# A change to a kernel

A Trainium2 kernel in raw Bass for eight cores. Each change is traced through the code before it is run; then its result is given, and at the end why.

## The inputs

From the reference program:

~~~python
kernel_name = 'mk_xattn_ffn_d2_seqx_r8_0dd54a'
~~~

The reference program's inputs, by name, type and shape, before any split over the cores:

~~~text
x: float32 [8, 256, 256]
ctx_2048: float32 [8, 64, 256]
L0_xattn_ln_w: float32 [256]
L0_xattn_ln_b: float32 [256]
L0_xattn_wq: float32 [2048, 256]
L0_xattn_wq_scale: float32 []
L0_xattn_q_in_scale: float32 [256]
L0_xattn_wqx: float32 [2048, 256]
L0_xattn_wqx_scale: float32 []
L0_xattn_qx_in_scale: float32 [256]
L0_xattn_wk: float32 [1024, 256]
L0_xattn_wk_scale: float32 []
L0_xattn_k_in_scale: float32 [256]
L0_xattn_wv: float32 [1024, 256]
L0_xattn_wv_scale: float32 []
L0_xattn_v_in_scale: float32 [256]
L0_xattn_w_kv_x: float32 [2048, 256]
L0_xattn_qln_w: float32 [128]
L0_xattn_qln_b: float32 [128]
L0_xattn_kln_w: float32 [128]
L0_xattn_kln_b: float32 [128]
L0_xattn_qxln_w: float32 [128]
L0_xattn_qxln_b: float32 [128]
L0_xattn_kxln_w: float32 [128]
L0_xattn_kxln_b: float32 [128]
L0_xattn_wproj: float32 [256, 4096]
L0_xattn_proj_w_scale: float32 []
L0_xattn_proj_in_scale: float32 []
L0_xattn_proj_smooth: float32 [4096]
L0_ffn_expert_bias: float32 [8]
L0_ffn_gate_w: float32 [8, 256]
L0_ffn_w1: float32 [8, 128, 256]
L0_ffn_w2: float32 [8, 256, 128]
L0_ffn_w3: float32 [8, 128, 256]
L0_ffn_sw1: float32 [128, 256]
L0_ffn_sw2: float32 [256, 128]
L0_ffn_sw3: float32 [128, 256]
L1_xattn_wq: float32 [256, 256]
L1_xattn_bq: float32 [256]
L1_xattn_wkv: float32 [512, 256]
L1_xattn_bkv: float32 [512]
L1_xattn_wp: float32 [256, 256]
L1_xattn_bp: float32 [256]
L1_ffn_select_weight: float32 [8, 256, 8]
L1_ffn_select_mean_diff: float32 [8, 256]
L1_ffn_imp_center: float32 [8]
L1_ffn_imp_slope: float32 [8]
L1_ffn_lora_update: float32 [8, 256, 8]
L1_ffn_lora_degen: float32 [8, 256, 8]
L1_ffn_bias_w: float32 [8, 256]
L1_ffn_debias_w: float32 [8, 256]
~~~

## The kernel

This version passes the check below. Parts that the changes do not touch are left out, as marked.

~~~python
import concourse.bass as bass
from concourse import mybir
from contextlib import ExitStack
import numpy as np
F32 = mybir.dt.float32
F32R = mybir.dt.float32r
BF16 = mybir.dt.bfloat16
F16 = mybir.dt.float16
U16 = mybir.dt.uint16
U32 = mybir.dt.uint32
ALU = mybir.AluOpType
ACT = mybir.ActivationFunctionType
AX = mybir.AxisListType
CORES = 8
B, S, SC, D, HD = 1, 256, 64, 256, 128
G, NH = 8, 16
KT = D // 128
TT = S // 128
# ... lines 19 to 22 left out
Q_IN, QX_IN, K_IN, V_IN = range(4)
# ... lines 24 to 29 left out
        self.engine, self.semaphore, self.count = engine, semaphore, 0
    def tick(self, instruction):
        self.count += 1
        return instruction.then_inc(self.semaphore, 1)
    def settle(self):
        self.engine.wait_ge(self.semaphore, self.count)
def wait(engine, semaphore, value):
    if value > 0:
        engine.wait_ge(semaphore, value)
# ... lines 39 to 41 left out
def spread(column, shape):
    return column.unsqueeze(2).to_broadcast(shape)
# ... lines 44 to 46 left out
def attention_layer0(nc, sem, sb, early_sb, ps, P, work, w_q, xs_parts, x, ctxT, x1, x1_ready, ident, minus_half,
# ... lines 48 to 50 left out
    KINDS = (K_IN, Q_IN, QX_IN, V_IN)
    K_BANKS, CK_BANK, V_BANK, CV_BANKS = ((2, 3), (6, 7)), 4, 5, (5, 4)
    CHUNK = 512
# ... lines 54 to 84 left out
    pT = sb("pT", [128, 2, TT, S])
# ... lines 86 to 89 left out
    kT, v, qT = (work[:, i * G * S:(i + 1) * G * S] for i in range(3))
# ... lines 91 to 94 left out
    qT = qT.rearrange("p (a b s) -> p a b s", a=2, b=2)
# ... lines 96 to 132 left out
     out_done) = semaphores("scores_done top_ready exp_ready p_ready pT_done pT_ready pv_done y_ready cat_ready out_done")
# ... lines 134 to 147 left out
        for which, loaded in enumerate((w_kx_in, w_vx_in)):
# ... lines 149 to 153 left out
        tick, settle = pool_ticks.tick, pool_ticks.settle
# ... lines 155 to 208 left out
    def scalar(act, beside):
# ... lines 210 to 220 left out
        def context_normalised():
            act.wait_ge(kx_shift_ready, 1)
            act.wait_ge(kx_rstd_ready, 1)
            for j in range(HALF_G):
                cols = slice(j * HD, (j + 1) * HD)
                last = nc.scalar.activation(kx_norm[:, cols], ps_kx[:, cols], ACT.Identity, scale=kx_rstd[:, j:j + 1],
                                            bias=kx_shift[:, j:j + 1])
# ... lines 228 to 232 left out
        def keys_normalised(half):
            act.wait_ge(k_shift_ready, half + 1)
            for j in range(HALF_G):
                at = half * CHUNK + j * HD
                last = nc.scalar.activation(k_norm[:, 0, at:at + HD], ps[:, K_BANKS[half][0], j * HD:(j + 1) * HD],
                                            ACT.Identity, scale=k_rstd[:, half, 0, j:j + 1],
                                            bias=k_shift[:, half, j:j + 1])
# ... lines 240 to 249 left out
        def first_queries_normalised():
            act.wait_ge(q_shift_ready, 1)
            for j in range(4):
                cols = slice(j * HD, (j + 1) * HD)
                last = nc.scalar.activation(q_norm[:, 0, cols], ps_q[:, 0, cols], ACT.Identity,
                                            scale=q_rstd[:, 0, j:j + 1], bias=q_shift[:, j:j + 1])
            last.then_inc(q_norm0_ready, 1)
        def first_queries_out():
            act.wait_ge(qT_done, 1)
            nc.scalar.activation(qT[:, 0, 0, :], ps_q[:, 0, :], ACT.Identity, scale=q_affine[:, 0, 0:1],
                                 bias=q_affine[:, 0, 1:2]).then_inc(qT_ready, 1)
# ... lines 261 to 265 left out
        def queries_out(g):
            for kind in range(2):
                act.wait_ge(qT_done, 2 * g + kind + 1)
                wait(act, scores_done, TT * (2 * g - 2))
                nc.scalar.activation(qT[:, g % 2, kind, :], ps_q[:, kind, :], ACT.Identity,
                                     scale=q_affine[:, kind, 0:1], bias=q_affine[:, kind, 1:2]).then_inc(qT_ready, 1)
# ... lines 272 to 280 left out
        def probabilities_out(i):
            act.wait_ge(pT_done, i + 1)
            wait(act, pv_done, i - 1)
            nc.scalar.activation(pT[:, i % 2], ps_pT, ACT.Copy)
            for t in range(TT):
                keys, rows = slice(t * SC, (t + 1) * SC), slice(t * 128, (t + 1) * 128)
                last = nc.scalar.activation(pxT[keys, i % 2, rows], ps_pxT[keys], ACT.Copy)
            last.then_inc(pT_ready, 1)
        def over_smooth(i):
            act.wait_ge(pv_done, i + 1)
            wait(act, cat_ready, i - 1)
            for part in range(2):
                c = part * NH + i
                last = nc.scalar.activation(y[:, i % 2, part * S:(part + 1) * S], ps_o[i][:, part, :], ACT.Copy,
                                            scale=inv_smooth[:, c:c + 1])
# ... lines 296 to 339 left out
    def vector(dve, beside):
        ticks = Ticks(dve, dve_order)
        tick, settle = ticks.tick, ticks.settle
# ... lines 343 to 414 left out
        def keys_normalised(half):
            for j in range(HALF_G):
                at = half * CHUNK + j * HD
# ... lines 418 to 447 left out
        def first_queries_normalised():
            for j in range(4):
                cols = slice(j * HD, (j + 1) * HD)
# ... lines 451 to 470 left out
        def queries_normalised(g):
            wait(dve, qT_done, 2 * g)
            for j in range(4):
                cols = slice(j * HD, (j + 1) * HD)
# ... lines 475 to 558 left out
    def tensor(pe, beside):
# ... lines 560 to 576 left out
        def context_keys():
            pe.wait_ge(ctx_in, 16)
            pe.wait_ge(w_kx_in, 32)
            for kt in range(KT):
                for c in range(2):
                    last = nc.tensor.matmul(ps[c * SC:(c + 1) * SC, CK_BANK], ctxT[:, kt, 0],
                                            w_kvx[:, 0, c, kt], start=kt == 0, stop=kt == KT - 1,
                                            skip_group_check=True)
# ... lines 585 to 621 left out
        def queries(g):
# ... lines 623 to 626 left out
            for n, t in places if g else sorted(places):
                kind, cols = (Q_IN, QX_IN)[n], slice(n * 2 * HD, (n + 1) * 2 * HD)
# ... lines 629 to 642 left out
        def scores(i):
            g, s = divmod(i, 2)
            pe.wait_ge(qT_ready, 2 * g + 2)
            if i == 0:
                for ready in (kT0_ready, kT1_ready):
                    pe.wait_ge(ready, 1)
                pe.wait_ge(kxT_ready, 1)
            for t in range(TT):
                wait(pe, exp_ready, TT * (i - 1) + t + 1 if i else 0)
                rows = slice(s * S + t * 128, s * S + (t + 1) * 128)
                nc.tensor.matmul(ps_s[:, t, 0:S], qT[:, g % 2, 0, rows], kT[:, g, :], start=True, stop=True)
                nc.tensor.matmul(ps_s[:, t, S:S + SC], qT[:, g % 2, 1, rows], kxT[:, g % HALF_G, g // HALF_G], start=True, stop=True
                                 ).then_inc(scores_done, 1)
        def probabilities_transposed(i):
            s = i % 2
            wait(pe, pT_ready, i)
            if i == 0:
                pe.wait_ge(vx_ready, 2)
            for t in range(TT):
                pe.wait_ge(p_ready, TT * i + t + 1)
                rows = slice(t * 128, (t + 1) * 128)
                for k in range(TT):
                    nc.tensor.transpose(ps_pT[:, k, rows], p[:, s, t, k * 128:(k + 1) * 128], ident[:])
            nc.tensor.transpose(ps_pxT, px[:, s].rearrange("p t s -> p (t s)"), ident[:]).then_inc(pT_done, 1)
        def values_weighted(i):
            g, s = divmod(i, 2)
            cols = slice(g * HD, (g + 1) * HD)
            pe.wait_ge(pT_ready, i + 1)
            if i < NH - 1:
                wait(pe, y_ready, i)
            if i == 0:
                for ready in (v0_ready, v1_ready, kT0_ready, kT1_ready):
                    pe.wait_ge(ready, 2)
            for k in range(TT):
                nc.tensor.matmul(ps_o[i][:, 0, :], v[:, k, cols], pT[:, s, k, :], start=k == 0, stop=k == TT - 1)
            nc.tensor.matmul(ps_o[i][:, 1, :], vx[:, cols], pxT[:, s, :], start=True, stop=True).then_inc(pv_done, 1)
        def projected(i):
# ... lines 680 to 687 left out
            last.then_inc(out_done, 1)
# ... lines 689 to 727 left out
def row_tile_layers(nc, sem, sb, ps, P, work, w_q, xs_parts, ctx2T, x1, x1_ready, ident, minus_half, freed, freed_at,
                    queries_done, queries_done_at, queries_left, queries_left_at, out, out_stored):
    E, HID = 8, 128
    NE = E + 1
    UNITS = TT * NE
    ORDER = (E, *range(E))
    UP_BANKS, HT_BANK, SUM_BANKS, SCORE_BANKS, CHAIN_BANKS = (1, 2, 5), 3, (4, 0), ((6, 5), (1, 2)), (7, 0)
    H, DH = 16, 16
    OT = D // 128
    HPT = H // OT
    PAIRS = H // 2
    HALF = D // OT * SC // DH
    INT_MAX, LEAST, NEAREST = 127.0, 1e-8, 1.5 * 2.0 ** 23
    SOFT_SCALE = 1.0 / float(np.sqrt(DH))
    N, SEL, RANK = 8, 8, 8
    NS, NR = N * SEL, N * RANK
    COLS = NS + N + NR
    BACK = NR + N
    TURN_BANKS, DOT_BANK = (3, 5), 4
    WT_BANKS, SCALES_BANK, KK_BANK, VV_BANK = (0, 1), 7, 5, 6
# ... lines 748 to 751 left out
    p, pT = (work[:, i * TT * H * SC:(i + 1) * TT * H * SC] for i in range(2))
    p = p.rearrange("p (t n) -> p t n", t=TT)
    pT = pT.rearrange("p (t j s) -> p t j s", t=TT, j=PAIRS)
    z, x2, centered, rows, twice, kept, x2_biased, scaled, zT, rowsT = (
        work[:, 2 * TT * H * SC + i * TT * D:2 * TT * H * SC + (i + 1) * TT * D] for i in range(10))
    z, x2, centered, rows, twice, kept, x2_biased, scaled = (
# ... lines 758 to 772 left out
    number = sb("number", [128, E])
# ... lines 774 to 782 left out
    half = sb("half", [128, TT, NE])
# ... lines 784 to 787 left out
    hT = sb("hT", [HID, 2, 128])
    w_raw = sb("w_raw", [128, 2, OT, D])
    w_amax = sb("w_amax", [128, 2, OT])
    w_scale = sb("w_scale", [128, 2, OT])
    w_inv = sb("w_inv", [128, 2, OT])
    wT = sb("wT", [128, 2, KT, D], BF16)
    w_kv = sb("w_kv", [128, KT, 2 * D])
    ones = sb("ones", [128, 128])
    minus_nearest = sb("minus_nearest", [128, 1])
    diag = sb("diag", [128, 2, OT, 128])
# ... lines 798 to 805 stand in the diff
    k_blocks = sb("k_blocks", [128, OT, HPT, SC])
    values = sb("values", [128, D])
    value_mask = sb("value_mask", [128, 2, DH + 1])
    v_blocks = sb("v_blocks", [128, PAIRS, 2, DH + 1])
    x_amax = sb("x_amax", [128, TT])
    x_scale = sb("x_scale", [128, TT])
    x_soft = sb("x_soft", [128, TT])
# ... lines 813 to 819 stand in the diff
    o = sb("o", [128, TT, D])
    o_amax = sb("o_amax", [128, TT])
    o_scale = sb("o_scale", [128, TT])
    o_inv = sb("o_inv", [128, TT])
    oqT = sb("oqT", [128, TT, KT, 128], BF16)
    x3 = sb("x3", [128, TT, D])
# ... lines 826 to 832 stand in the diff
    norm = sb("norm", [128, TT, N])
    sq = sb("sq", [128, TT, NS])
    center_norm = sb("center_norm", [128, TT, N])
    slope_over = sb("slope_over", [128, TT, N])
    f_score = sb("f_score", [128, TT, N])
# ... lines 838 to 851 stand in the diff
     h_ready, hT_done, hT_ready, down_done, x2_ready) = semaphores(
# ... lines 853 to 862 stand in the diff
        "f1_", "var_ready rstd_ready rows_ready rowsT_done rowsT_ready zz_ready dots_done norm_ready sq_ready arg_ready "
        "exp_ready chosen_ready cT_done cT_ready back_done twice_ready result_ready")
    MOE_IN, A1_IN, F1_IN = 16 * 4, 16 * 7, 16 * 5
    def unit(u):
# ... lines 867 to 872 stand in the diff
    def both(row):
        return row.unsqueeze(1).to_broadcast([128, TT, row.shape[1]])
    def pairs(tile):
        return tile.rearrange("p (j a n) -> p j a n", j=PAIRS, a=2)
    def sync(sp):
        def by_rows(name):
            return P[name].rearrange("(t p) n -> p t n", p=128)
        sp.wait_ge(freed, freed_at)
        for dst, src in ((gate_w[:], by_rows("gate_w")), (gate_b[:], P["gate_b"].partition_broadcast(128)),
                         (up[:].rearrange("p e t n -> p (e t n)"), P["up"]),
                         (down[:].rearrange("p e n -> p (e n)"), P["down"])):
            sp.dma_start(dst, src).then_inc(moe_in, 16)
# ... lines 885 to 896 stand in the diff
        sp.wait_ge(out_stored, 16 * TT)
    def gpsimd(pool):
        def constants():
            pool.wait_ge(freed, freed_at)
            nc.gpsimd.iota(number[:], pattern=[[1, E]], base=0, channel_multiplier=0,
                           allow_small_or_imprecise_dtypes=True).then_inc(consts_ready, 1)
            nc.gpsimd.memset(half[:], 0.5).then_inc(consts_ready, 1)
# ... lines 904 to 909 stand in the diff
            pool.wait_ge(masks_made, 2)
            nc.gpsimd.affine_select(out=key_mask[:], in_=key_mask[:], compare_op=ALU.is_ge, fill=0.0, base=0,
                                    pattern=[[-DH, HPT]], channel_multiplier=1).then_inc(masks_made, 1)
            pool.wait_ge(masks_made, 3)
            nc.gpsimd.affine_select(out=key_mask[:], in_=key_mask[:], compare_op=ALU.is_ge, fill=0.0, base=DH - 1,
                                    pattern=[[DH, HPT]], channel_multiplier=-1).then_inc(consts_ready, 1)
            nc.gpsimd.affine_select(out=value_mask[:, 0, :], in_=value_mask[:, 0, :], compare_op=ALU.is_ge, fill=0.0,
                                    base=SC - 1, pattern=[[0, DH + 1]], channel_multiplier=-1
                                    ).then_inc(consts_ready, 1)
            nc.gpsimd.affine_select(out=value_mask[:, 1, :], in_=value_mask[:, 1, :], compare_op=ALU.is_ge, fill=0.0,
                                    base=-SC, pattern=[[0, DH + 1]], channel_multiplier=1).then_inc(consts_ready, 1)
        def key_blocks():
            pool.wait_ge(kk_ready, 1)
            pool.wait_ge(consts_ready, 8)
            for ot in range(OT):
                last = nc.gpsimd.tensor_tensor(k_blocks[:, ot], keysT[:, ot:ot + 1].to_broadcast([128, HPT, SC]),
                                               spread(key_mask[:], [128, HPT, SC]), ALU.mult)
            last.then_inc(k_blocks_ready, 1)
        def inverse_deviation(layer, t, var_ready, ready):
            pool.wait_ge(var_ready, t + 1)
            nc.gpsimd.tensor_tensor(rstd[:, layer, t:t + 1], mv[:, layer, t, 1:2], minus_half[:, 0:1], ALU.pow
                                    ).then_inc(ready, 1)
        def biased(t):
            pool.wait_ge(x2_ready, t + 1)
# ... lines 934 to 940 stand in the diff
                constants()
            if step == 1:
# ... lines 943 to 945 left out
        def up_highs():
            pool.wait_ge(queries_done, TT * UP_HIGH_GROUPS)
            nc.gpsimd.dma_start(all_up_high, P["up"]).then_inc(up_high_in, 16)
# ... lines 949 to 961 left out
    def scalar(act):
        def weights_out(w):
            act.wait_ge(wT_done, w + 1)
            nc.scalar.activation(wT[:, w], bank(WT_BANKS[w]).rearrange("p (k n) -> p k n", k=KT), ACT.Identity,
                                 bias=minus_nearest[:, 0:1]).then_inc(wT_ready, 1)
        def keys_out():
            act.wait_ge(kk_done, 1)
            act.wait_ge(a1_in, A1_IN)
            for ot in range(OT):
                last = nc.scalar.activation(keysT[:, ot], ps[:, KK_BANK, ot * SC:(ot + 1) * SC], ACT.Identity,
                                            bias=bk[:, ot:ot + 1])
            last.then_inc(kk_ready, 1)
        def output_scales_out():
            act.wait_ge(scales_done, 1)
            nc.scalar.activation(wp_scale[:], ps[:, SCALES_BANK, D:2 * D], ACT.Copy).then_inc(wp_scale_ready, 1)
        def rows_out(t):
# ... lines 978 to 981 left out
            nc.scalar.activation(zT_high[:, t], zT[:, t], ACT.Copy).then_inc(zT_high_ready, 1)
        def router_exponentials(t):
            act.wait_ge(logits_done, t + 1)
            nc.scalar.activation(score[:, t], ps[:, 0, 0:E], ACT.Exp, scale=-1.0).then_inc(m_exp_ready, 1)
        def gate(u):
            t, e, s = unit(u)
            act.wait_ge(up_done, u + 1)
            wait(act, chosen_ready, t + (u % NE > 0))
            wait(act, h_ready, u - 1)
            nc.scalar.activation(th[:, s], ps[:, up_bank(u), 0:HID], ACT.Tanh, scale=half[:, t, e:e + 1]
                                 ).then_inc(th_ready, 1)
# ... lines 993 to 1011 stand in the diff
            nc.scalar.activation(part, part, ACT.Exp, scale=x_soft[:, t:t + 1]).then_inc(a_exp_ready, 1)
        def probabilities_out(t, ot):
            act.wait_ge(pT_done, OT * t + ot + 1)
            half = slice(ot * (PAIRS // OT), (ot + 1) * (PAIRS // OT))
            nc.scalar.activation(pT[:, t, half].rearrange("p j s -> p (j s)"), bank(SCORE_BANKS[t][ot]), ACT.Copy
                                 ).then_inc(pT_ready, 1)
        def output_whole_out(t):
            act.wait_ge(oT_done, t + 1)
            nc.scalar.activation(oqT[:, t].rearrange("p k s -> p (k s)"), ps[:, CHAIN_BANKS[t], 0:D], ACT.Identity,
                                 bias=minus_nearest[:, 0:1]).then_inc(oqT_ready, 1)
        def adapted_rows_out(t):
            act.wait_ge(rowsT_done, t + 1)
            nc.scalar.activation(rowsT[:, t].rearrange("p k s -> p (k s)"), ps[:, TURN_BANKS[t], 0:D], ACT.Copy
                                 ).then_inc(rowsT_ready, 1)
# ... lines 1026 to 1039 stand in the diff
                    weights_out(w)
        def layers():
            keys_out()
            rows_out(0)
            router_exponentials(0)
            for u in range(UNITS + 2):
                if u < UNITS:
# ... lines 1047 to 1049 left out
                if u == 1:
                    router_exponentials(1)
                if 0 <= u - 2:
# ... lines 1053 to 1072 stand in the diff
                adapted_rows_out(t)
            products_squared()
            gate_exponentials()
            chosen_out()
        return beside, layers
    def vector(dve):
        ticks = Ticks(dve, late_order)
        tick, settle = ticks.tick, ticks.settle
        def weights_whole(w):
            if w == 0:
                dve.wait_ge(a1_in, A1_IN)
# ... lines 1084 to 1092 left out
            last.then_inc(w_whole_ready, 1)
        def scale_diagonals():
# ... lines 1095 to 1097 left out
            last.then_inc(diag_ready, 1)
        def own_products():
            dve.wait_ge(f1_in, F1_IN)
# ... lines 1101 to 1112 left out
            last.then_inc(own_ready, 1)
        def value_blocks():
            dve.wait_ge(vv_done, 1)
            tick(nc.vector.tensor_tensor(values[:], ps[:, VV_BANK, 0:D], bv_rows[:], ALU.add))
            dve.wait_ge(consts_ready, 8)
            nc.vector.tensor_copy(v_blocks[:, :, :, DH:], value_mask[:, :, DH:].unsqueeze(1).to_broadcast(
                [128, PAIRS, 2, 1]))
            settle()
            nc.vector.tensor_tensor(v_blocks[:, :, :, 0:DH], pairs(values[:]),
                                    value_mask[:, :, 0:DH].unsqueeze(1).to_broadcast([128, PAIRS, 2, DH]), ALU.mult
                                    ).then_inc(v_blocks_ready, 1)
# ... lines 1124 to 1131 stand in the diff
            settle()
            tick(nc.vector.bn_aggr(mv[:, layer, t], stats[:, t, :]))
        def variance_ready(layer, t, ready):
            settle()
            nc.vector.tensor_scalar(mv[:, layer, t, 1:2], mv[:, layer, t, 1:2], EPS, None, ALU.add).then_inc(ready, 1)
        def statistics(layer, t, src, ready):
            spread_of(t, src)
            mean_and_variance(layer, t)
            variance_ready(layer, t, ready)
        def normalised(layer, t, src, out, rstd_ready, ready):
            dve.wait_ge(rstd_ready, t + 1)
# ... lines 1143 to 1151 left out
        def router_scores(t):
            dve.wait_ge(m_exp_ready, t + 1)
# ... lines 1154 to 1177 left out
        def hidden(u):
# ... lines 1179 to 1183 left out
            wait(dve, hT_done, u - 1)
# ... lines 1185 to 1187 left out
        def experts_added(t):
            dve.wait_ge(down_done, NE * (t + 1))
            nc.vector.tensor_tensor(x2[:, t], ps[:, SUM_BANKS[t], 0:D], x1[:, t], ALU.add).then_inc(x2_ready, 1)
            dve.wait_ge(x2_ready, t + 1)
            statistics(1, t, x2, a_var_ready)
        def greatest(t):
            tick(nc.vector.tensor_scalar(centered[:, t], x2[:, t], mv[:, 1, t, 0:1], None, ALU.subtract))
            settle()
            tick(nc.vector.tensor_reduce(x_amax[:, t:t + 1], centered[:, t], AX.X, ALU.max, apply_absolute_value=True))
        def rows_whole(t):
            dve.wait_ge(a_rstd_ready, t + 1)
            settle()
# ... lines 1200 to 1213 stand in the diff
            heads = slice(ot * HPT, (ot + 1) * HPT)
            tick(nc.vector.tensor_reduce(top[:, t, heads], scores, AX.X, ALU.max))
            settle()
            nc.vector.tensor_tensor(p[:, t, ot * HALF:(ot + 1) * HALF].rearrange("p (h s) -> p h s", s=SC), scores,
                                    spread(top[:, t, heads], [128, HPT, SC]), ALU.subtract).then_inc(shifted_ready, 1)
        def output_whole(t):
            dve.wait_ge(o_done, OT * (t + 1))
# ... lines 1221 to 1233 left out
            nc.vector.tensor_scalar(o[:, t], o[:, t], o_inv[:, t:t + 1], NEAREST, ALU.mult, ALU.add
                                    ).then_inc(o_whole_ready, 1)
        def output_scaled(t):
            dve.wait_ge(out_done, t + 1)
# ... lines 1238 to 1240 left out
        def attention_added(t):
            dve.wait_ge(biased_ready, t + 1)
            settle()
            nc.vector.tensor_tensor(x3[:, t], scaled[:, t], x2_biased[:, t], ALU.add).then_inc(x3_ready, 1)
        def adapters_spread(t):
            dve.wait_ge(x3_ready, t + 1)
# ... lines 1247 to 1255 left out
            adapters_spread(1)
            mean_and_variance(2, 1)
            variance_ready(2, 1, f_var_ready)
# ... lines 1259 to 1268 stand in the diff
            tick(nc.vector.tensor_tensor(slope_over[:], slope_over[:], both(slope[:]), ALU.mult))
            dve.wait_ge(sq_ready, 1)
            tick(nc.vector.tensor_reduce(f_score[:], sq[:].rearrange("p t (n s) -> p t n s", s=SEL), AX.X, ALU.add))
# ... lines 1272 to 1275 left out
        def adapter_chosen():
# ... lines 1277 to 1279 left out
            tick(nc.vector.reciprocal(f_score[:], f_score[:]))
# ... lines 1281 to 1283 left out
            settle()
            for t in range(TT):
                tick(nc.vector.max_index(f_best_at[:, t], f_best[:, t], f_score[:, t]))
# ... lines 1287 to 1300 stand in the diff
                                                    in1=twice[:, t], op0=ALU.mult, op1=ALU.subtract))
        def adapted():
            settle()
            for t in range(TT):
                dve.wait_ge(back_done, t + 1)
                nc.vector.scalar_tensor_tensor(out=scaled[:, t], in0=ps[:, CHAIN_BANKS[t], 0:D],
                                               scalar=f_best[:, t, 0:1], in1=kept[:, t], op0=ALU.mult,
                                               op1=ALU.subtract).then_inc(result_ready, 1)
        def up_lows(first, end):
            if first == 0:
                dve.wait_ge(moe_in, MOE_IN)
# ... lines 1312 to 1326 left out
        def layers(first_layers_result):
# ... lines 1328 to 1358 left out
            experts_added(1)
            greatest(1)
            rows_whole(1)
# ... lines 1362 to 1367 stand in the diff
            for t in range(TT):
                normalised(2, t, x3, rows, f_rstd_ready, rows_ready)
            gate_arguments()
# ... lines 1371 to 1373 left out
    def tensor(pe):
        def keep_warm(number, products):
            keep_busy(nc, bank(number), ident, products)
        def tile_transposed(out, src, done):
            for kt in range(KT):
                last = nc.tensor.transpose(out[:, kt * 128:(kt + 1) * 128], src[:, kt * 128:(kt + 1) * 128], ident[:])
            last.then_inc(done, 1)
        def context_products():
            pe.wait_ge(a1_in, A1_IN)
# ... lines 1383 to 1387 left out
            last.then_inc(kk_done, 1)
# ... lines 1389 to 1391 left out
            last.then_inc(vv_done, 1)
        def weights_transposed(w):
            pe.wait_ge(w_whole_ready, w + 1)
            for ot in range(OT):
                for kt in range(KT):
                    at = kt * D + ot * 128
# ... lines 1398 to 1400 left out
        def scales_along_rows():
            pe.wait_ge(diag_ready, 1)
            pe.wait_ge(consts_ready, 8)
            pe.wait_ge(x1_ready, TT)
            for which in range(2):
                for ot in range(OT):
                    at = which * D + ot * 128
# ... lines 1408 to 1410 left out
        def rows_transposed(t):
            pe.wait_ge(z_ready, t + 1)
            pe.wait_ge((wT_ready, m_exp_ready)[t], 1)
# ... lines 1414 to 1419 left out
        def expert_up(u):
# ... lines 1421 to 1425 left out
            wait(pe, h_ready, u - len(UP_BANKS) + 1)
            if u == len(UP_BANKS) - 1:
                pe.wait_ge(kk_ready, 1)
            parts = ((zT_high, up_high[e]), (zT_high, up_low[e]), (zT_low, up_high[e]))
            for kt in range(KT):
                for n, (rows_part, up_part) in enumerate(parts):
                    last = nc.tensor.matmul(ps[:, up_bank(u), 0:2 * HID], rows_part[:, t, kt], up_part[:, kt],
                                            start=kt + n == 0, stop=kt + n == KT + len(parts) - 2)
# ... lines 1434 to 1441 stand in the diff
            if u == NE:
                pe.wait_ge(m_exp_ready, TT)
            nc.tensor.matmul(ps[:, SUM_BANKS[t], 0:D], hT[:, s], down[:, e], start=u % NE == 0, stop=u % NE == NE - 1
# ... lines 1445 to 1466 stand in the diff
                             start=True, stop=True).then_inc(scores_done, 1)
        def probabilities_transposed(t, ot):
            pe.wait_ge(a_exp_ready, OT * t + ot + 1)
            for j in range(PAIRS // OT):
                at = ot * HALF + j * 128
                last = nc.tensor.transpose(ps[:, SCORE_BANKS[t][ot], j * 128:(j + 1) * 128], p[:, t, at:at + 128],
                                           ident[:])
            last.then_inc(pT_done, 1)
        def values_weighted(t, ot):
            pe.wait_ge(pT_ready, OT * t + ot + 1)
            for j in range(ot * PAIRS // OT, (ot + 1) * PAIRS // OT):
                at = j * 2 * (DH + 1)
                last = nc.tensor.matmul(ps[:, CHAIN_BANKS[t], at:at + 2 * (DH + 1)], pT[:, t, j],
                                        v_blocks[:, j].rearrange("p a n -> p (a n)"), start=True, stop=True)
            last.then_inc(o_done, 1)
        def output_transposed(t):
            pe.wait_ge(o_whole_ready, t + 1)
            tile_transposed(bank(CHAIN_BANKS[t]), o[:, t], oT_done)
        def projected(t):
            pe.wait_ge(oqT_ready, t + 1)
# ... lines 1487 to 1489 left out
            last.then_inc(out_done, 1)
        def own_products_summed():
            pe.wait_ge(x2_ready, 1)
            pe.wait_ge(own_ready, 1)
            for t in range(TT):
                for kt in range(KT):
                    nc.tensor.matmul(products[:, t], ones[:], w_own[:, kt], start=t + kt == 0, stop=False,
                                     skip_group_check=True)
        def adapted_rows_transposed(t):
            pe.wait_ge(rows_ready, t + 1)
            tile_transposed(bank(TURN_BANKS[t]), rows[:, t], rowsT_done)
        def adapter_dots(t):
            pe.wait_ge(rowsT_ready, t + 1)
            for kt in range(KT):
                last = nc.tensor.matmul(products[:, t], rowsT[:, t, kt], w_f[:, kt], start=False,
                                        stop=t == TT - 1 and kt == KT - 1, skip_group_check=True)
            last.then_inc(dots_done, 1)
# ... lines 1507 to 1513 stand in the diff
            pe.wait_ge(x3_ready, TT)
            for t in range(TT):
                nc.tensor.matmul(ps[:, CHAIN_BANKS[t], 0:D], chosenT[:, t * 128:(t + 1) * 128], back[:], start=True,
# ... lines 1517 to 1522 left out
        def layers():
# ... lines 1524 to 1526 left out
            pe.wait_ge(moe_in, MOE_IN)
            rows_transposed(0)
            logits(0)
            for u in range(UNITS + 1):
                if u < UNITS:
                    expert_up(u)
                if u == 0:
# ... lines 1534 to 1575 stand in the diff
            keep_warm(TURN_BANKS[0], 5)
            for t in range(TT):
                adapted_rows_transposed(t)
            for t in range(TT):
                adapter_dots(t)
            keep_warm(SCORE_BANKS[0][0], 14)
# ... lines 1582 to 1585 left out
def megakernel(nc, P, out):
    sem = nc.alloc_semaphore
    out_stored = sem("out_stored")
    with nc.cleanup_on_exit(), ExitStack() as kept:
        def kept_sb(name, shape, dt=F32):
            return kept.enter_context(nc.sbuf_tensor(name, shape, dt))
        x, x1 = kept_sb("x", [128, TT, D]), kept_sb("x1", [128, TT, D])
        ctxT = kept_sb("ctxT", [128, KT, 2, SC])
        ident = kept_sb("ident", [128, 128])
        minus_half = kept_sb("minus_half", [128, TT * G])
        work = kept_sb("work", [128, 3 * G * S + 3 * TT * 4 * HD])
        ps = kept.enter_context(nc.psum_tensor("ps", [128, 8, 512], F32))
        w_q = kept_sb("w_q", [128, G, KT, 4 * HD], F32R)
        xs_parts = kept_sb("xs_parts", [128, 2, 4, KT, S], F32R)
        x1_ready, kT_done, q_done, qT_ready = (
            sem(name) for name in ("x1_ready", "a0_kT_done", "a0_q_done", "a0_qT_ready"))
        with ExitStack() as early:
            def sb(name, shape, dt=F32):
                return kept.enter_context(nc.sbuf_tensor("a0_" + name, shape, dt))
            def early_sb(name, shape, dt=F32):
                return early.enter_context(nc.sbuf_tensor("a0_" + name, shape, dt))
            attention0 = attention_layer0(nc, sem, sb, early_sb, ps, P, work, w_q, xs_parts, x, ctxT, x1, x1_ready, ident,
                                          minus_half, kT_done, q_done, qT_ready)
        def late_sb(name, shape, dt=F32):
            return kept.enter_context(nc.sbuf_tensor("late_" + name, shape, dt))
        late = row_tile_layers(nc, sem, late_sb, ps, P, work, w_q, xs_parts, ctxT, x1, x1_ready, ident, minus_half, kT_done,
# ... lines 1612 to 1637 left out
def kernel(**inputs):
# ... lines 1639 to 1645 left out
    def by_rows(v):
        return v.reshape(-1, 128).T
# ... lines 1648 to 1690 left out
    P = {name[3:]: nc.dram_tensor(name, a.shape, F32, kind="ExternalInput").ap() for name, a in cores[0].items()}
# ... lines 1692 to 1695 left out
~~~

## The check

Each version is built for the chip and then run in the instruction-level simulator with its race detector on. The run must end, and the outputs must be finite and agree with the reference within bounds. A version can fail by a data race, a semaphore race, a deadlock, NaN or inf, wrong values, a read of memory that it has not written, or a refusal by the build. The simulator fills memory that was never written with NaN and refuses most reads of bytes that still belong to an earlier tile.

## Change 1, to the kernel above

~~~diff
--- before.py
+++ after.py
@@ -798,8 +798,8 @@
     wp_scale = sb("wp_scale", [128, D])
     bp_rows = sb("bp_rows", [128, D])
     bv_rows = sb("bv_rows", [128, D])
-    bq = sb("bq", [1, D])
-    bq_over = sb("bq_over", [1, D])
+    bq_rows = sb("bq_rows", [128, D])
+    bq_over = sb("bq_over", [128, D])
     bk = sb("bk", [128, OT])
     keysT = sb("keysT", [128, OT, SC])
     key_mask = sb("key_mask", [128, HPT])
@@ -813,7 +813,7 @@
     x_inv = sb("x_inv", [128, TT])
     x_step = sb("x_step", [128, TT])
     xT = sb("xT", [128, TT, KT, 128], BF16)
-    inv_row = sb("inv_row", [1, TT, 128])
+    inv_diag = sb("inv_diag", [128, TT, 128])
     qT = sb("qT", [128, TT, OT, 128])
     top = sb("top", [128, TT, H])
     total = sb("total", [128, TT, H])
@@ -826,7 +826,7 @@
     w_f = sb("w_f", [128, KT, COLS])
     debias = sb("debias", [128, KT, N])
     w_own = sb("w_own", [128, KT, COLS])
-    back = sb("back", [BACK, D])
+    back = sb("back", [128, D])
     center = sb("center", [128, N])
     slope = sb("slope", [128, N])
     zz = sb("zz", [128, TT])
@@ -838,14 +838,14 @@
     f_best = sb("f_best", [128, TT, 8])
     f_best_at = sb("f_best_at", [128, TT, 8], U32)
     f_best_no = sb("f_best_no", [128, TT])
-    f_chosen = sb("f_chosen", [128, TT, BACK])
-    chosenT = sb("chosenT", [BACK, S])
+    f_chosen = sb("f_chosen", [128, TT, 128])
+    chosenT = sb("chosenT", [128, S])
     def semaphores(prefix, names):
         return [sem(prefix + name) for name in names.split()]
-    (moe_in, a1_in, f1_in, consts_ready, masks_made, w_whole_ready, diag_ready, own_ready, kk_done, kk_ready, vv_done,
+    (moe_in, a1_in, f1_in, consts_ready, padding_made, masks_made, w_whole_ready, diag_ready, own_ready, kk_done, kk_ready, vv_done,
      wT_done, wT_ready, scales_done, wp_scale_ready, bq_over_ready, k_blocks_ready, v_blocks_ready,
      late_order) = semaphores(
-        "late_", "moe_in a1_in f1_in consts_ready masks_made w_whole_ready diag_ready own_ready kk_done kk_ready vv_done "
+        "late_", "moe_in a1_in f1_in consts_ready padding_made masks_made w_whole_ready diag_ready own_ready kk_done kk_ready vv_done "
         "wT_done wT_ready scales_done wp_scale_ready bq_over_ready k_blocks_ready v_blocks_ready order")
     (m_var_ready, m_rstd_ready, z_ready, zT_done, zT_ready, logits_done, m_exp_ready, chosen_ready, up_high_in,
      up_low_ready, zT_high_ready, zT_low_ready, up_done, th_ready,
@@ -853,10 +853,10 @@
         "m_", "var_ready rstd_ready z_ready zT_done zT_ready logits_done exp_ready chosen_ready up_high_in "
         "up_low_ready zT_high_ready zT_low_ready up_done th_ready "
         "h_ready hT_done hT_ready down_done x2_ready")
-    (a_var_ready, a_rstd_ready, whole_ready, wholeT_done, xT_ready, q_done, qT_ready, scores_done, shifted_ready,
+    (a_var_ready, a_rstd_ready, inv_ready, inv_diag_ready, whole_ready, wholeT_done, xT_ready, q_done, qT_ready, scores_done, shifted_ready,
      a_exp_ready, pT_done, pT_ready, o_done, o_whole_ready, oT_done, oqT_ready, out_done, biased_ready,
      x3_ready) = semaphores(
-        "a1_", "var_ready rstd_ready whole_ready wholeT_done xT_ready q_done qT_ready scores_done shifted_ready "
+        "a1_", "var_ready rstd_ready inv_ready inv_diag_ready whole_ready wholeT_done xT_ready q_done qT_ready scores_done shifted_ready "
         "exp_ready pT_done pT_ready o_done o_whole_ready oT_done oqT_ready out_done biased_ready x3_ready")
     (f_var_ready, f_rstd_ready, rows_ready, rowsT_done, rowsT_ready, zz_ready, dots_done, norm_ready, sq_ready,
      arg_ready, f_exp_ready, f_chosen_ready, cT_done, cT_ready, back_done, twice_ready, result_ready) = semaphores(
@@ -867,6 +867,8 @@
         return u // NE, ORDER[u % NE], u % 2
     def bank(number):
         return ps[:, number]
+    def hidden_bank(u):
+        return UP_BANKS[0] if u == UNITS - 2 else HT_BANK
     def up_bank(u):
         return UP_BANKS[u % len(UP_BANKS)]
     products = bank(DOT_BANK).rearrange("p (t n) -> p t n", t=TT)[:, :, 0:COLS]
@@ -885,12 +887,14 @@
         for dst, src in ((w_raw[:, 0], by_rows("a1_wq")), (w_raw[:, 1], by_rows("a1_wp")), (w_kv[:], by_rows("a1_wkv")),
                          (bp_rows[:], P["a1_bp"].partition_broadcast(128)),
                          (bv_rows[:], P["a1_bv"].partition_broadcast(128)),
-                         (bq[:], P["a1_bq"].rearrange("(a n) -> a n", a=1)), (bk[:], P["a1_bk"])):
+                         (bq_rows[:], P["a1_bq"].partition_broadcast(128)), (bk[:], P["a1_bk"])):
             sp.dma_start(dst, src).then_inc(a1_in, 16)
-        for dst, src in ((w_f[:], by_rows("f1_w")), (debias[:], by_rows("f1_debias")), (back[:], P["f1_back"]),
+        for dst, src in ((w_f[:], by_rows("f1_w")), (debias[:], by_rows("f1_debias")),
                          (center[:], P["f1_center"].partition_broadcast(128)),
                          (slope[:], P["f1_slope"].partition_broadcast(128))):
             sp.dma_start(dst, src).then_inc(f1_in, 16)
+        sp.wait_ge(padding_made, 1)
+        sp.dma_start(back[0:BACK], P["f1_back"]).then_inc(f1_in, 16)
         for t in range(TT):
             sp.wait_ge(result_ready, t + 1)
             sp.dma_start(out.rearrange("(p t) d -> p t d", p=128)[:, t], scaled[:, t]).then_inc(out_stored, 16)
@@ -904,6 +908,8 @@
             nc.gpsimd.memset(half_sq[:], 0.5).then_inc(consts_ready, 1)
             nc.gpsimd.memset(ones[:], 1.0).then_inc(consts_ready, 1)
             nc.gpsimd.memset(minus_nearest[:], -NEAREST).then_inc(consts_ready, 1)
+            nc.gpsimd.memset(f_chosen[:], 0.0)
+            nc.gpsimd.memset(back[:], 0.0).then_inc(padding_made, 1)
             nc.gpsimd.memset(key_mask[:], 1.0).then_inc(masks_made, 1)
             nc.gpsimd.memset(value_mask[:], 1.0).then_inc(masks_made, 1)
         def masks():
@@ -934,7 +940,7 @@
             pool.wait_ge(a1_in, A1_IN)
             nc.gpsimd.tensor_tensor(x2_biased[:, t], x2[:, t], bp_rows[:], ALU.add).then_inc(biased_ready, 1)
         def twice_kept(t):
-            pool.wait_ge(rows_ready, t + 1)
+            pool.wait_ge(rows_ready, TT)
             nc.gpsimd.tensor_tensor(twice[:, t], x3[:, t], rows[:, t], ALU.add).then_inc(twice_ready, 1)
         def beside(step):
             if step == 0:
@@ -993,19 +999,20 @@
         def hidden_out(u):
             act.wait_ge(hT_done, u + 1)
             wait(act, down_done, u - 1)
-            nc.scalar.activation(hT[:, u % 2], ps[:, HT_BANK, 0:128], ACT.Copy).then_inc(hT_ready, 1)
+            nc.scalar.activation(hT[:, u % 2], ps[:, hidden_bank(u), 0:128], ACT.Copy).then_inc(hT_ready, 1)
+        def inverse_diagonal(t):
+            act.wait_ge(inv_ready, t + 1)
+            nc.scalar.activation(inv_diag[:, t], ident[:], ACT.Copy, scale=x_inv[:, t:t + 1]
+                                 ).then_inc(inv_diag_ready, 1)
         def whole_out(t):
             act.wait_ge(wholeT_done, t + 1)
-            chain = bank(CHAIN_BANKS[t])
-            nc.scalar.activation(xT[:, t].rearrange("p k s -> p (k s)"), chain[:, 0:D], ACT.Identity,
-                                 bias=minus_nearest[:, 0:1])
-            nc.scalar.activation(inv_row[:, t], chain[0:1, D:D + 128], ACT.Copy, scale=INT_MAX).then_inc(xT_ready, 1)
+            nc.scalar.activation(xT[:, t].rearrange("p k s -> p (k s)"), ps[:, CHAIN_BANKS[t], 0:D], ACT.Identity,
+                                 bias=minus_nearest[:, 0:1]).then_inc(xT_ready, 1)
         def queries_out(t):
             act.wait_ge(q_done, t + 1)
             for ot in range(OT):
-                last = nc.scalar.activation(qT[:, t, ot], ps[:, CHAIN_BANKS[t], ot * 128:(ot + 1) * 128], ACT.Copy,
-                                            scale=w_scale[:, 0, ot:ot + 1])
-            last.then_inc(qT_ready, 1)
+                nc.scalar.activation(qT[:, t, ot], ps[:, CHAIN_BANKS[t], D + ot * 128:D + (ot + 1) * 128], ACT.Copy,
+                                     scale=w_scale[:, 0, ot:ot + 1]).then_inc(qT_ready, 1)
         def exponentials(t, ot):
             act.wait_ge(shifted_ready, OT * t + ot + 1)
             part = p[:, t, ot * HALF:(ot + 1) * HALF]
@@ -1026,14 +1033,14 @@
             nc.scalar.activation(kept[:, t], rows[:, t], ACT.Square, accum_out=zz[:, t:t + 1]).then_inc(zz_ready, 1)
         def products_squared():
             act.wait_ge(dots_done, TT)
-            act.wait_ge(norm_ready, TT)
+            act.wait_ge(norm_ready, 1)
             nc.scalar.activation(sq[:], products[:, :, 0:NS], ACT.Square).then_inc(sq_ready, 1)
         def gate_exponentials():
             act.wait_ge(arg_ready, 1)
             nc.scalar.activation(f_score[:], f_score[:], ACT.Exp, scale=-1.0).then_inc(f_exp_ready, 1)
         def chosen_out():
             act.wait_ge(cT_done, 1)
-            nc.scalar.activation(chosenT[:], ps[0:BACK, TURN_BANKS[0], 0:S], ACT.Copy).then_inc(cT_ready, 1)
+            nc.scalar.activation(chosenT[:], ps[:, TURN_BANKS[0], 0:S], ACT.Copy).then_inc(cT_ready, 1)
         def beside(step):
             if step == COPY_STEP:
                 for w in range(2):
@@ -1053,20 +1060,22 @@
                     hidden_out(u - 2)
                 if u == 4:
                     output_scales_out()
+                if u == 14:
+                    inverse_diagonal(0)
                 if u == 15:
                     whole_out(0)
                 if u == 16:
                     queries_out(0)
             exponentials(0, 0)
             probabilities_out(0, 0)
+            inverse_diagonal(1)
             whole_out(1)
+            queries_out(1)
             exponentials(0, 1)
-            queries_out(1)
             probabilities_out(0, 1)
             for ot in range(OT):
                 exponentials(1, ot)
-            for ot in range(OT):
-                probabilities_out(1, ot)
+            probabilities_out(1, 1)
             for t in range(TT):
                 output_whole_out(t)
             for t in range(TT):
@@ -1124,8 +1133,8 @@
         def query_bias_over():
             dve.wait_ge(scales_done, 1)
             dve.wait_ge(wp_scale_ready, 1)
-            nc.vector.tensor_tensor(bq_over[:], ps[0:1, SCALES_BANK, 0:D], bq[:], ALU.mult
-                                    ).then_inc(bq_over_ready, 1)
+            nc.vector.scalar_tensor_tensor(out=bq_over[:], in0=ps[:, SCALES_BANK, 0:D], scalar=INT_MAX, in1=bq_rows[:],
+                                           op0=ALU.mult, op1=ALU.mult).then_inc(bq_over_ready, 1)
         def spread_of(t, src):
             tick(nc.vector.bn_stats(stats[:, t, :], src[:, t]))
         def mean_and_variance(layer, t):
@@ -1200,14 +1209,19 @@
             tick(nc.vector.tensor_scalar(x_scale[:, t:t + 1], x_amax[:, t:t + 1], rstd[:, 1, t:t + 1], INT_MAX * LEAST,
                                          ALU.mult, ALU.max))
             settle()
-            tick(nc.vector.reciprocal(x_inv[:, t:t + 1], x_scale[:, t:t + 1]))
-            tick(nc.vector.tensor_scalar(x_soft[:, t:t + 1], x_scale[:, t:t + 1], SOFT_SCALE / INT_MAX, None, ALU.mult))
-            settle()
+            nc.vector.reciprocal(x_inv[:, t:t + 1], x_scale[:, t:t + 1]).then_inc(inv_ready, 1)
+            dve.wait_ge(inv_ready, t + 1)
             tick(nc.vector.tensor_scalar(x_step[:, t:t + 1], x_inv[:, t:t + 1], INT_MAX, rstd[:, 1, t:t + 1], ALU.mult,
                                          ALU.mult))
             settle()
             nc.vector.tensor_scalar(centered[:, t], centered[:, t], x_step[:, t:t + 1], NEAREST, ALU.mult, ALU.add
                                     ).then_inc(whole_ready, 1)
+            tick(nc.vector.tensor_scalar(x_soft[:, t:t + 1], x_scale[:, t:t + 1], SOFT_SCALE / INT_MAX, None, ALU.mult))
+        def probabilities_out(t, ot):
+            dve.wait_ge(pT_done, OT * t + ot + 1)
+            half = slice(ot * (PAIRS // OT), (ot + 1) * (PAIRS // OT))
+            nc.vector.tensor_copy(pT[:, t, half].rearrange("p j s -> p (j s)"), bank(SCORE_BANKS[t][ot])
+                                  ).then_inc(pT_ready, 1)
         def shifted(t, ot):
             dve.wait_ge(scores_done, OT * t + ot + 1)
             scores = bank(SCORE_BANKS[t][ot]).rearrange("p (h s) -> p h s", s=SC)
@@ -1259,10 +1273,10 @@
         def gate_arguments():
             dve.wait_ge(zz_ready, TT)
             dve.wait_ge(dots_done, TT)
-            for t in range(TT):
-                nc.vector.tensor_scalar(norm[:, t], products[:, t, NS:NS + N], -2.0, zz[:, t:t + 1], ALU.mult, ALU.add
-                                        ).then_inc(norm_ready, 1)
-            dve.wait_ge(norm_ready, TT)
+            nc.vector.scalar_tensor_tensor(out=norm[:], in0=products[:, :, NS:NS + N], scalar=-2.0,
+                                           in1=spread(zz[:], [128, TT, N]), op0=ALU.mult, op1=ALU.add
+                                           ).then_inc(norm_ready, 1)
+            dve.wait_ge(norm_ready, 1)
             tick(nc.vector.reciprocal(slope_over[:], norm[:]))
             tick(nc.vector.tensor_tensor(center_norm[:], norm[:], both(center[:]), ALU.mult))
             settle()
@@ -1287,14 +1301,13 @@
             settle()
             tick(nc.vector.tensor_copy(f_best_no[:], f_best_at[:, :, 0]))
             settle()
-            for t in range(TT):
-                tick(nc.vector.tensor_scalar(f_chosen[:, t, NR:], number[:], f_best_no[:, t:t + 1], None, ALU.is_equal))
-            settle()
-            for t in range(TT):
-                last = nc.vector.tensor_tensor(f_chosen[:, t, 0:NR].rearrange("p (n s) -> p n s", s=RANK),
-                                               products[:, t, NS + N:COLS].rearrange("p (n s) -> p n s", s=RANK),
-                                               spread(f_chosen[:, t, NR:], [128, N, RANK]), ALU.mult)
-            last.then_inc(f_chosen_ready, 1)
+            tick(nc.vector.tensor_tensor(f_chosen[:, :, NR:BACK], both(number[:]), spread(f_best_no[:], [128, TT, N]),
+                                         ALU.is_equal))
+            settle()
+            nc.vector.tensor_tensor(f_chosen[:, :, 0:NR].rearrange("p t (n s) -> p t n s", s=RANK),
+                                    products[:, :, NS + N:COLS].rearrange("p t (n s) -> p t n s", s=RANK),
+                                    f_chosen[:, :, NR:BACK].unsqueeze(3).to_broadcast([128, TT, N, RANK]), ALU.mult
+                                    ).then_inc(f_chosen_ready, 1)
             dve.wait_ge(twice_ready, TT)
             for t in range(TT):
                 tick(nc.vector.scalar_tensor_tensor(out=kept[:, t], in0=rows[:, t], scalar=f_best[:, t, 0:1],
@@ -1362,6 +1375,7 @@
             shifted(0, 1)
             for ot in range(OT):
                 shifted(1, ot)
+            probabilities_out(1, 0)
             for t in range(TT):
                 output_whole(t)
             attention_outputs()
@@ -1434,8 +1448,8 @@
             last.then_inc(up_done, 1)
         def hidden_transposed(u):
             pe.wait_ge(h_ready, u + 1)
-            wait(pe, hT_ready, u)
-            nc.tensor.transpose(ps[:, HT_BANK, 0:128], h[:, u % 2], ident[:]).then_inc(hT_done, 1)
+            wait(pe, hT_ready, u if hidden_bank(u) == HT_BANK else 0)
+            nc.tensor.transpose(ps[:, hidden_bank(u), 0:128], h[:, u % 2], ident[:]).then_inc(hT_done, 1)
         def expert_down(u):
             t, e, s = unit(u)
             pe.wait_ge(hT_ready, u + 1)
@@ -1445,22 +1459,27 @@
                              ).then_inc(down_done, 1)
         def whole_transposed(t):
             pe.wait_ge(whole_ready, t + 1)
-            pe.wait_ge((bq_over_ready, m_exp_ready)[t], t + 1)
-            chain = bank(CHAIN_BANKS[t])
-            nc.tensor.transpose(chain[0:1, D:D + 128], x_inv[:, t:t + 1], ident[:])
-            tile_transposed(chain, centered[:, t], wholeT_done)
+            tile_transposed(bank(CHAIN_BANKS[t]), centered[:, t], wholeT_done)
+        def query_biases(t):
+            pe.wait_ge(inv_diag_ready, t + 1)
+            pe.wait_ge(bq_over_ready, 1)
+            if t:
+                pe.wait_ge(m_exp_ready, TT)
+            for ot in range(OT):
+                at = D + ot * 128
+                nc.tensor.matmul(ps[:, CHAIN_BANKS[t], at:at + 128], bq_over[:, ot * 128:(ot + 1) * 128],
+                                 inv_diag[:, t], start=ot == 0, stop=False, skip_group_check=True)
         def queries(t):
             pe.wait_ge(xT_ready, t + 1)
-            pe.wait_ge(bq_over_ready, 1)
             for ot in range(OT):
-                cols = slice(ot * 128, (ot + 1) * 128)
-                into = ps[:, CHAIN_BANKS[t], cols]
+                at = D + ot * 128
                 for kt in range(KT):
-                    nc.tensor.matmul(into, wT[:, 0, kt, cols], xT[:, t, kt], start=kt == 0, stop=False)
-                last = nc.tensor.matmul(into, bq_over[:, cols], inv_row[:, t], start=False, stop=True)
+                    last = nc.tensor.matmul(ps[:, CHAIN_BANKS[t], at:at + 128], wT[:, 0, kt, ot * 128:(ot + 1) * 128],
+                                            xT[:, t, kt], start=False, stop=ot == OT - 1 and kt == KT - 1,
+                                            skip_group_check=True)
             last.then_inc(q_done, 1)
         def scores(t, ot):
-            pe.wait_ge(qT_ready, t + 1)
+            pe.wait_ge(qT_ready, OT * t + ot + 1)
             pe.wait_ge(k_blocks_ready, 1)
             pe.wait_ge(v_blocks_ready, 1)
             nc.tensor.matmul(bank(SCORE_BANKS[t][ot]), qT[:, t, ot], k_blocks[:, ot].rearrange("p h s -> p (h s)"),
@@ -1507,7 +1526,7 @@
         def chosen_transposed():
             pe.wait_ge(f_chosen_ready, 1)
             for t in range(TT):
-                last = nc.tensor.transpose(ps[0:BACK, TURN_BANKS[0], t * 128:(t + 1) * 128], f_chosen[:, t], ident[:])
+                last = nc.tensor.transpose(ps[:, TURN_BANKS[0], t * 128:(t + 1) * 128], f_chosen[:, t], ident[:])
             last.then_inc(cT_done, 1)
         def adapter_back():
             pe.wait_ge(cT_ready, 1)
@@ -1534,42 +1553,41 @@
                     rows_transposed(1)
                 if u == 1:
                     logits(1)
-                if 0 <= u - 3:
+                if 0 <= u - 3 < UNITS - 3:
                     expert_down(u - 3)
-                if 0 <= u - 2:
+                if 0 <= u - 2 < UNITS - 2:
                     hidden_transposed(u - 2)
                 if u == 15:
+                    query_biases(0)
                     whole_transposed(0)
                 if u == 16:
                     queries(0)
-                if u == UNITS - 1:
-                    scores(0, 0)
+            hidden_transposed(UNITS - 2)
+            scores(0, 0)
             hidden_transposed(UNITS - 1)
-            for u in range(UNITS - 2, UNITS):
+            for u in range(UNITS - 3, UNITS):
                 expert_down(u)
             scores(0, 1)
-            keep_warm(TURN_BANKS[0], 3)
+            keep_warm(TURN_BANKS[0], 2)
             probabilities_transposed(0, 0)
-            keep_warm(TURN_BANKS[0], 8)
+            keep_warm(TURN_BANKS[0], 6)
+            query_biases(1)
             whole_transposed(1)
-            keep_warm(TURN_BANKS[0], 2)
+            keep_warm(TURN_BANKS[0], 1)
             queries(1)
-            probabilities_transposed(0, 1)
-            keep_warm(TURN_BANKS[0], 1)
             for ot in range(OT):
                 scores(1, ot)
-            for ot in range(OT):
-                values_weighted(0, ot)
-            keep_warm(TURN_BANKS[0], 2)
+            probabilities_transposed(0, 1)
+            values_weighted(0, 0)
             probabilities_transposed(1, 0)
-            keep_warm(TURN_BANKS[0], 2)
+            values_weighted(0, 1)
             probabilities_transposed(1, 1)
             for ot in range(OT):
                 values_weighted(1, ot)
             output_transposed(0)
             keep_warm(TURN_BANKS[0], 2)
             projected(0)
-            keep_warm(TURN_BANKS[0], 4)
+            keep_warm(TURN_BANKS[0], 3)
             output_transposed(1)
             projected(1)
             own_products_summed()
~~~

### Trace

1. The diff, in order.
- Tensors: `bq_rows` and `bq_over` become 128 rows, `inv_diag` replaces `inv_row`, and `back`, `f_chosen`, `chosenT` are padded to 128.
- Semaphores: `padding_made`, `inv_ready`, `inv_diag_ready` are new.
- `hidden_bank(u)` sends u = 16 to bank 1.
- sync: `bq_rows` is broadcast, and the `back` DMA moves last behind `padding_made`.
- Pool: two memsets; `twice_kept` waits for TT.
- ACT: `inverse_diagonal`, one-instruction `whole_out`, queries read at D:2D with one increment per ot, new order, `probabilities_out(1, 0)` removed.
- DVE: `bq_over` scaled by INT_MAX, `x_soft` moved, `probabilities_out` added, batched `norm` and `f_chosen`.
- PE: `query_biases`, accumulating `queries`, new tail order.

2. Space: `[1, D]` tensors already reserve 1024 bytes on every partition, so `bq_rows`, `bq_over` and `inv_diag` cost nothing more. `f_chosen` goes from 2·72·4 = 576 to 1024 bytes. Growth is 448 bytes per partition.

3. Do the DMA counts hold? f1 now has w_f, debias, center, slope (4) plus `back` = 5, so 80 = `F1_IN`. a1 keeps 7 = 112. The `back` DMA follows the memset of `back` through `padding_made`. The memset of `f_chosen` carries no increment, but each Q7 core finishes its share of it before starting the next memset, and that memset's increment covers all cores. DVE waits `f1_in` ≥ 80 in `own_products`, hence after `padding_made`. The padding columns are ordered and both operands of the 128-row product are finite.

4. Does `hidden_bank` break the expert pipeline? UNITS = 18. u = 16 writes bank 1, last used by `up_bank(15)`; `h_ready` ≥ 17 places this after hidden(15). The loop does downs 0..14 and transposes 0..15. `hidden_transposed(17)` waits `hT_ready` ≥ 17, that is hidden_out(16), which waits `down_done` ≥ 15: already issued. hidden_out(17) waits `down_done` ≥ 16, supplied by expert_down(15), which needs `hT_ready` ≥ 16. No cycle. scores(1, 0) in bank 1 follows expert_down(17), so hidden_out(16) has read it.

5. Is the bias product right? `bq_over` is the scale row times 127 times bq, the same on every partition k; `inv_diag` is diag(x_inv). The product at (m, n) is bq_over[n, m]·x_inv[n], the old value. `query_bias_over` takes one PSUM input, which is legal. Bank 7 is free after `bq_over_ready`, since that follows `wp_scale_ready`. Bank 0 is free for t = 1 because `inv_ready` = 2 follows `experts_added(1)`.

6. Does the bias survive until `queries`? PE order is `query_biases(0)`, `whole_transposed(0)`, `queries(0)`. The bias stands at columns 256:512 of bank 7 with bits set. The transposes then write columns 0:256 of the same bank. The Trainium skill's PSUM page says a `first_mm` matmul clears the written-bits of the whole 2 KiB bank over its quadrants, and a later write without it overwrites where the bit is clear. `transpose` shows no flag here; the repeated fp32 transposes into `HT_BANK` must not accumulate, which suggests that it starts a group. If so, `start=False` in `queries` overwrites the bias. The result would be finite with bq missing. How large bq is, and the builder's flag for transposes, are not printed, so this is a strong possibility of wrong values and not a certainty.

7. Does the tail deadlock? ACT: exp(0,0), pT out(0,0), inverse_diagonal(1), whole_out(1), queries_out(1), exp(0,1), pT out(0,1), exp(1,0), exp(1,1), pT out(1,1). PE: scores(0,1), pT(0,0), biases(1), whole(1), queries(1), scores(1,·), pT(0,1), values(0,0), pT(1,0), values(0,1), pT(1,1), values(1,·). DVE: shifted(0,1), shifted(1,0), shifted(1,1), pT out(1,0). Each wait has its producer earlier on its own queue: scores(1,·) wait `qT_ready` 3 and 4; pT(0,1) waits `a_exp_ready` 2; the DVE copy waits `pT_done` 3. The printed part ends.

8. Are `pT_ready` counts still in order? Before, ACT made all four increments. Now ACT makes 1 and 2 for t = 0, then `nc.vector.tensor_copy(...).then_inc(pT_ready, 1)` on DVE for (1, 0) and ACT's copy for (1, 1). `values_weighted(1, 0)` does `pe.wait_ge(pT_ready, OT * t + ot + 1)`, that is ≥ 3, and reads `pT[:, 1, 0:4]`, the DVE half.

9. Could ACT's (1, 1) increment come first? ACT's copy waits `pT_done` ≥ 4 and then runs. PE reaches pT(1, 1) after values(0, 1), which only needs `pT_ready` ≥ 2. Neither PE nor ACT waits for the DVE copy in between. The DVE copy starts from `pT_done` ≥ 3. So after `pT_done` = 4 both copies may be in flight, on two independent engines. The count of 3 can be DVE's or ACT's. If it is ACT's, PE reads `pT[:, 1, 0:4]` while DVE may still be writing. The overview page of the skill says engines synchronise only through semaphores; nothing else orders these two. DVE being likely earlier in time is no ordering. This is a wait that different increments can meet, and it is so in the program's order on every run.

10. Remaining places. `qT_ready` is only ACT's, `inv_ready` only DVE's, `norm_ready` a single increment with waits lowered to 1. The batched `f_chosen` has a settle between its column write and use. DVE reads bank 1 while PE writes and ACT reads bank 2: no bank conflict. `twice_kept` waiting for TT lies after both row writes.

11. Weighing: the shared `pT_ready` with a wait of 3 is fixed in the code and a race detector should object there, during the attention tail. The lost query bias shows only in the final comparison, and depends on the transpose's flag and the size of bq. The forecast is a semaphore race, with wrong values next.

Verdict before the run: it fails with a semaphore race (chance of passing: 12 in 100).

### Result

The version failed with a semaphore race.

~~~text
SemaphoreRace: Activation (I-786) increments semaphore 227:a1_pT_ready from 3 to 4 and is not ordered after PE (I-2924)'s wait for it >= 3, which can be met by DVE (I-1650) (incremented it to 3) and also by this update: on hardware the wait may pass after either.
~~~

## Trying a fix

Steps 8 and 9 found it: I-1650 is DVE's (1, 0) copy, I-786 ACT's (1, 1) copy, I-2924 PE's wait for 3. ACT's increment must follow DVE's, so ACT waits for each preceding `pT_ready` count; one shared semaphore then suffices.

~~~diff
--- before.py
+++ after.py
@@ -1020,4 +1020,5 @@
         def probabilities_out(t, ot):
             act.wait_ge(pT_done, OT * t + ot + 1)
+            wait(act, pT_ready, OT * t + ot)
             half = slice(ot * (PAIRS // OT), (ot + 1) * (PAIRS // OT))
             nc.scalar.activation(pT[:, t, half].rearrange("p j s -> p (j s)"), bank(SCORE_BANKS[t][ot]), ACT.Copy
~~~

ACT's last increment now follows DVE's, so count 3 proves that the DVE half is written. DVE's copy needs only `pT_done` 3 and earlier shifts whose scores precede it, so no cycle forms. DVE's increment already follows ACT's second through `a_exp_ready` and the transposes. The remaining risk is step 6: transposes after `query_biases` may clear its bits and lose the bias, which would appear as wrong values. Chance of passing: 62 in 100.

The patched version gave wrong values.

~~~text
output 0 (8, 256, 256): relative error 1.001e-01 (under 2e-2 is asked for); farthest at (0, 124, 201): -7.3371262550354 for 1.2380095720291138
~~~

### A second try, on top of the first

The run shows the first fault gone; the one it hid now shows, likely that of step 6. The message says that relative error is 0.1001 against 2e-2. `query_biases(t)` writes columns 256:512 of its `CHAIN_BANKS` bank, `whole_transposed(t)` then writes 0:256 there. By the Trainium skill's PSUM page, a starting write clears the written-bits of the whole bank over its quadrants; that `transpose` starts is inferred. `queries(t)` with `start=False` then overwrites the bias at kt = 0 and adds only kt = 1. The change's two early calls set this off. The repair opens the group after the transposes, and after ACT's read of them: behind `xT_ready`. The `bq_over_ready` wait is kept before the transposes, which overwrite the scales in bank 7.

~~~diff
--- before.py
+++ after.py
@@ -1461,4 +1461,5 @@
         def whole_transposed(t):
             pe.wait_ge(whole_ready, t + 1)
+            pe.wait_ge(bq_over_ready, 1)
             tile_transposed(bank(CHAIN_BANKS[t]), centered[:, t], wholeT_done)
         def query_biases(t):
@@ -1473,4 +1474,5 @@
         def queries(t):
             pe.wait_ge(xT_ready, t + 1)
+            query_biases(t)
             for ot in range(OT):
                 at = D + ot * 128
@@ -1560,5 +1562,4 @@
                     hidden_transposed(u - 2)
                 if u == 15:
-                    query_biases(0)
                     whole_transposed(0)
                 if u == 16:
@@ -1573,5 +1574,4 @@
             probabilities_transposed(0, 0)
             keep_warm(TURN_BANKS[0], 6)
-            query_biases(1)
             whole_transposed(1)
             keep_warm(TURN_BANKS[0], 1)
~~~

No transpose now stands between the bias product and the products added to it, so every `start=False` write meets set bits or, for the second bias block, an intended overwrite. ACT has read the transposed columns before the bank is written again. All awaited increments come from ACT or DVE work that does not need the bias, so no cycle forms. The risk is that another numerical fault in left-out lines contributes to the error. Chance of passing: 87 in 100.

The patched version passed the check.

The pass bears out both causes together: moving the bias product behind `xT_ready` brought the values within bounds. It was not run on a chip. The patch cures both faults. It gives up running the bias product before the transposes, and the overlap of ACT's last `pT` copy with DVE's. PE first passes `bq_over_ready` in `whole_transposed(0)`: for t = 1 the added wait is redundant, and so is the one in `query_biases` for both t. No run tested that wait alone, and the builder's transpose flag remains inferred.

## Why change 1 failed

A wait for a count proves one producer's work only if no other increment can supply that count. An increment left uncounted is safe when it is ordered after the wait or after the increments that the wait counted. Before the change ACT made all four `pT_ready` increments, in its queue order, and that protected `values_weighted`. A chip could be harmed: nothing else orders PE's read after the DVE copy, so PE could read `pT[:, 1, 0:4]` early; not run.

The second fault rests on the PSUM page: a starting write clears the written-bits of a whole bank over the written quadrants, so a group that is open in other columns loses them at the next starting write. Before the change `queries` opened each column block with `start=kt == 0` after the transposes and added the bias last, so no transpose stood inside a group. By the same page a chip raises no error for such a loss, only wrong numbers.

The trace in hindsight. Steps 8 and 9 decided the first result. Recounted: `f1_in` 5·16 = 80, `a1_in` 7·16 = 112, growth 1024 − 576 = 448 bytes, UNITS 2·9 = 18.

Step 6 decided the second. It could not be seen in the first run, which stopped at the race. With the race mended the outputs were finite and wrong, and the patched version, in which no transpose lies between the bias product and `queries`, passed. That bears out its reading that the transposes clear the bits, though the flag itself is not printed. Step 11 named both faults in the order in which they appeared.

To carry over. When one of several increments of a counting semaphore moves to another engine, check for each intermediate wait whether another engine's increment can supply that count first; a total that still adds up does not order the intermediate counts. Between the write that opens a PSUM accumulation and the products added to it, let no starting write, a transpose included, touch the same bank and quadrants, whatever its columns.
